# A change to a kernel

A Trainium2 kernel in Tile for eight cores. Each change is traced through the code before it is run; then its result is given, and at the end why.

## The inputs

From the reference program:

~~~python
kernel_name = 'mk_flamingo_gated_d1_seqx_r4_95759a'
_drawn_inputs = setup_float32
def setup_float32(seed: int=0):
    np.random.seed(seed)
    _w = jnp.asarray
    def _rec_inputs():
        import jax
        import jax.numpy as jnp
        _rk = jax.random.key(0)
        x = 7.22e-05 + 1 * jax.random.normal(jax.random.fold_in(_rk, 1), (16, 128, 512), jnp.float32)
        _lenS = 128 - jax.random.randint(jax.random.fold_in(_rk, 7), (16,), 0, max(1, 128 // 4) + 1, jnp.int32)
        _lenS2 = 128 - jax.random.randint(jax.random.fold_in(_rk, 8), (16,), 0, max(1, 128 // 4) + 1, jnp.int32)
        _ctx_2048P = jax.random.normal(jax.random.fold_in(_rk, 11), (16, 16, 512), jnp.float32)
        _ctx_2048c = jax.random.dirichlet(jax.random.fold_in(_rk, 511), 0.3 * jnp.ones((16,), jnp.float32), (16, 128))
        _ctx_2048t = jnp.einsum('bsk,bkd->bsd', _ctx_2048c, _ctx_2048P)
        _ctx_2048t = _ctx_2048t * jax.lax.rsqrt(jnp.mean(jnp.square(_ctx_2048t)) + 1e-12) * 0.953939
        ctx_2048 = 4.13588e-05 + 0.999923 * (_ctx_2048t + 0.3 * jax.random.normal(jax.random.fold_in(_rk, 611), (16, 128, 512), jnp.float32))
        _g = jax.random.normal(jax.random.fold_in(_rk, 9001), (2, 1), jnp.float32)
        _g = jnp.sign(_g) * jnp.maximum(jnp.abs(_g), 1.0) + (_g == 0) * 1.0
        g_xattn = _g[0]
        g_ffn = _g[1]
        return (x, ctx_2048, g_xattn, g_ffn)
    x, ctx_2048, g_xattn, g_ffn = _rec_inputs()
    def _L0_xattn_setup():
        import jax, jax.numpy as jnp
        import numpy as np
        N_HEAD = 8
        key = jax.random.key(0)
        k1, k2, k3 = jax.random.split(key, 3)
        b, d, m = (4, 256, 512)
        c, n = (256, 512)
        q = jax.random.normal(k1, (b, d, m), dtype=jnp.float32)
        k = jax.random.normal(k2, (d // d * b, d, n), dtype=jnp.float32).reshape(b, d, n)
        v = jax.random.normal(k3, (b, c, n), dtype=jnp.float32)
        return {'q': q, 'k': k, 'v': v}
    _L0_xattn_all = _L0_xattn_setup()
    _L0_xattn_in = {k: v for k, v in _L0_xattn_all.items() if k in ()}
    del _L0_xattn_all
    def _L0_ffn_setup():
        import jax, jax.numpy as jnp
        import numpy as np
        B, S, H, E = (4, 512, 512, 8)
        key = jax.random.key(0)
        k_x, k_wg, k_w, k_b = jax.random.split(key, 4)
        x = jax.random.normal(k_x, (B, S, H), dtype=jnp.float32)
        wg = jax.random.normal(k_wg, (H, E), dtype=jnp.float32) * (1.0 / np.sqrt(H))
        W = jax.random.normal(k_w, (E, H, H), dtype=jnp.float32) * (1.0 / np.sqrt(H))
        b = jax.random.normal(k_b, (E, H), dtype=jnp.float32) * 0.01
        return {'x': x, 'wg': wg, 'W': W, 'b': b}
    _L0_ffn_all = _L0_ffn_setup()
    _L0_ffn_in = {k: v for k, v in _L0_ffn_all.items() if k in ('wg', 'W', 'b')}
    del _L0_ffn_all
    return {'x': x, 'ctx_2048': ctx_2048, 'g_xattn': g_xattn, 'g_ffn': g_ffn, 'L0_ffn_wg': _L0_ffn_in['wg'], 'L0_ffn_W': _L0_ffn_in['W'], 'L0_ffn_b': _L0_ffn_in['b']}
def setup_float32(seed=0):
    import zlib
    import numpy as np
    out = dict(_drawn_inputs(seed))
    spreads = {}
    factors = {'L0_ffn_b': 8.0}
    for name, (base, spread) in spreads.items():
        noise = np.random.default_rng([zlib.crc32(name.encode()), seed]).standard_normal(out[name].shape)
        drawn = base * np.exp(spread * noise) if base else spread * noise
        out[name] = jnp.asarray(drawn.astype(out[name].dtype))
    for name, factor in factors.items():
        out[name] = (out[name] * factor).astype(out[name].dtype)
    return out
def setup_inputs():
    return {k: jnp.asarray(v).astype(jnp.bfloat16) for k, v in setup_float32(0).items()}
~~~

## The kernel

This version passes the check below.

~~~python
import math
import concourse.bass as bass
from concourse import mybir
from concourse.masks import make_identity
ALU = mybir.AluOpType
ACTF = mybir.ActivationFunctionType
AX = mybir.AxisListType
BF = mybir.dt.bfloat16
F32 = mybir.dt.float32
U32 = mybir.dt.uint32
GROUPS = [list(range(8))]
SHARD = ("core_a", "core_b", "hbm")
def input_shard_spec():
    return {
        "x": (SHARD, None, None),
        "ctx_2048": (SHARD, None, None),
        "L0_ffn_W": (SHARD, None, None),
    }
def kernel(tc, ins, outs):
    nc = tc.nc
    x, ctx = ins["x"], ins["ctx_2048"]
    W, wg, bias = ins["L0_ffn_W"], ins["L0_ffn_wg"], ins["L0_ffn_b"]
    gx, gf = ins["g_xattn"], ins["g_ffn"]
    out = outs[0]
    V, G, S, T = nc.vector, nc.gpsimd, nc.scalar, nc.tensor
    with (
        tc.sbuf_pool(name="const", bufs=1) as cp,
        tc.sbuf_pool(name="work", bufs=2) as wp,
        tc.sbuf_pool(name="probs", bufs=3) as pp,
        tc.psum_pool(name="ps_s3", bufs=1) as ps3,
        tc.psum_pool(name="ps_s2", bufs=1) as ps2,
        tc.psum_pool(name="ps_a", bufs=1) as psa,
        tc.psum_pool(name="ps_o", bufs=1) as pso,
        tc.psum_pool(name="ps_x", bufs=1) as psx,
    ):
        x0 = [cp.tile([128, 512], BF, name=f"x0{b}") for b in range(2)]
        kk = [cp.tile([128, 512], BF, name=f"kk{b}") for b in range(2)]
        wsb = cp.tile([128, 4, 512], BF, name="wsb")
        wgs = cp.tile([128, 4, 8], BF, name="wgs")
        bsb = cp.tile([40, 512], BF, name="bsb")
        th_in = cp.tile([128, 2], BF, name="th_in")
        th = cp.tile([128, 2], F32, name="th")
        nc.sync.dma_start(out=x0[0][:], in_=x[0])
        S.dma_start(out=kk[0][:], in_=ctx[0])
        nc.sync.dma_start(out=wsb[:], in_=W[0].rearrange("(c p) h -> p c h", p=128))
        S.dma_start(out=x0[1][:], in_=x[1])
        S.dma_start(out=kk[1][:], in_=ctx[1])
        nc.sync.dma_start(out=wgs[:], in_=wg.rearrange("(c p) e -> p c e", p=128))
        nc.sync.dma_start(out=bsb[32:40, :], in_=bias[:, :])
        nc.sync.dma_start(out=th_in[:, 0:1], in_=gx[None, :].to_broadcast([128, 1]))
        xT = [cp.tile([128, 4, 128], BF, name=f"xT{b}") for b in range(2)]
        vT = [cp.tile([128, 4, 8, 17], BF, name=f"vT{b}") for b in range(2)]
        qh = [[cp.tile([128, 512], BF, name=f"qh{b}{p}") for p in range(2)] for b in range(2)]
        dummy = cp.tile([128, 1], F32, name="dummy")
        pidx = cp.tile([128, 1], mybir.dt.int32, name="pidx")
        par_i = cp.tile([128, 1], mybir.dt.int32, name="par_i")
        mpar = cp.tile([128, 2], F32, name="mpar")
        nhalf = cp.tile([128, 1], F32, name="nhalf")
        ident = cp.tile([128, 128], BF, name="ident")
        avg = cp.tile([128, 128], BF, name="avg")
        sel = cp.tile([8, 8, 128], BF, name="sel")
        ebase = cp.tile([128, 1], F32, name="ebase")
        iota8 = cp.tile([128, 8], F32, name="iota8")
        def consts():
            V.memset(dummy[:], 0.0)
            S.activation(dummy[:], dummy[:], ACTF.Exp)
            G.iota(pidx[:], pattern=[[0, 1]], base=0, channel_multiplier=1)
            G.memset(nhalf[:], -0.5)
            make_identity(nc, ident[:])
            for b in range(2):
                V.memset(vT[b][:, :, :, 16:17], 1.0)
            V.memset(avg[:], 1.0 / 512)
            V.memset(ebase[:], math.e)
            V.tensor_scalar(par_i[:], pidx[:], 4, 1, ALU.logical_shift_right, ALU.bitwise_and)
            V.tensor_copy(mpar[:, 1:2], par_i[:])
            V.tensor_scalar(mpar[:, 0:1], mpar[:, 1:2], -1.0, 1.0, ALU.mult, ALU.add)
        def consts2():
            G.iota(
                iota8[:], pattern=[[1, 8]], base=0, channel_multiplier=0, allow_small_or_imprecise_dtypes=True
            )
            G.memset(sel[:], 0.0)
            G.affine_select(
                out=sel[:], in_=sel[:], pattern=[[-1, 8], [0, 128]], compare_op=ALU.not_equal,
                fill=1.0, base=0, channel_multiplier=1,
            )
            G.dma_start(out=th_in[:, 1:2], in_=gf[None, :].to_broadcast([128, 1]))
        def rstd_of(dst, var_ap, n):
            ve = wp.tile([128, 1], F32, name="ve")
            V.tensor_scalar(ve[:n], var_ap, 1e-5, None, ALU.add)
            G.tensor_tensor(dst, ve[:n], nhalf[:n], ALU.pow)
        stat = {}
        def prep(b):
            st = wp.tile([128, 6], F32, name="bnst")
            V.bn_stats(st[:], x0[b][:])
            ag = cp.tile([128, 2], F32, name=f"bnag{b}")
            V.bn_aggr(ag[:], st[:])
            rs = wp.tile([128, 1], F32, name="rs")
            rstd_of(rs[:], ag[:, 1:2], 128)
            rm = cp.tile([128, 2], F32, name=f"rm{b}")
            V.tensor_scalar(rm[:], mpar[:], rs[:], None, ALU.mult)
            stat[b] = (ag, rm)
        def prep_q(b, p):
            ag, rm = stat[b]
            V.tensor_scalar(qh[b][p][:], x0[b][:], ag[:, 0:1], rm[:, p : p + 1], ALU.subtract, ALU.mult)
        def tr_v(b):
            tv = psx.tile([128, 4, 128], BF, name="xx")
            for c in range(4):
                T.transpose(tv[:, c], kk[b][:, c * 128 : (c + 1) * 128], ident[:])
            V.tensor_copy(vT[b][:, :, :, 0:16], tv[:].rearrange("p c (h r) -> p c h r", h=8))
        def tr_x(b):
            tx = psx.tile([128, 4, 128], BF, name="xx")
            for c in range(4):
                T.transpose(tx[:, c], x0[b][:, c * 128 : (c + 1) * 128], ident[:])
            V.tensor_copy(xT[b][:], tx[:])
        wT = cp.tile([128, 4, 512], BF, name="wT")
        wall = cp.tile([128, 8, 2048], BF, name="wall")
        def w_tr(c):
            tw = psx.tile([128, 512], BF, name="xx")
            for o in range(4):
                T.transpose(tw[:, o * 128 : (o + 1) * 128], wsb[:, o, c * 128 : (c + 1) * 128], ident[:])
            V.tensor_copy(wT[:, c], tw[:])
        def w_gather():
            with tc.collective(replica_groups=GROUPS, shared_outs=[wall[:]], sems=1) as cc:
                inc = cc.remote_dma_broadcast_einops(
                    wall[:], wT[:].rearrange("p c o -> p (c o)"), remote_sem=cc.sems[0], repeat="R p f -> S p R f"
                )
                cc.wait_inc(cc.sems[0], inc, acquire=[wall[:]])
        items = [(2 * b + p, c, j) for b in range(2) for p in range(2) for c in range(4) for j in range(4)]
        units, i = [], 0
        while i < 64:
            n = 3 if len(units) % 2 == 0 else 2
            units.append(items[i : i + n])
            i += n
        acc = {}
        def qk_exp(u):
            its = units[u]
            n = 3 if u % 2 == 0 else 2
            sp = (ps3 if u % 2 == 0 else ps2).tile([128, n, 512], F32, name=f"s{n}")
            for k, (g, c, j) in enumerate(its):
                b, p = g // 2, g % 2
                T.matmul(
                    sp[:, k], lhsT=kk[b][32 * j : 32 * j + 32, c * 128 : (c + 1) * 128],
                    rhs=qh[b][p][32 * j : 32 * j + 32, :], start=True, stop=True,
                )
            pr = pp.tile([128, n, 512], BF, name=f"p{n}")
            S.activation(pr[:, : len(its)], sp[:, : len(its)], ACTF.Exp, scale=0.25)
            return pr
        def pv(pr, k, g, c, j):
            b, p = g // 2, g % 2
            if c == 0 and j == 0:
                acc[g] = psa.tile([128, 4, 4, 17], F32, name="acc")
            for mc in range(4):
                T.matmul(
                    acc[g][:, mc, j], lhsT=pr[:, k, mc * 128 : (mc + 1) * 128], rhs=vT[b][:, c, 2 * j + p],
                    start=(c == 0 and j == 0 and mc == 0), stop=(c == 3 and j == 3 and mc == 3),
                    skip_group_check=True,
                )
        def act_tiles(nm, dt):
            return [cp.tile([128, 4, 128], dt, name=f"{nm}{b}") for b in range(2)]
        x1T, x1b = act_tiles("x1T", F32), act_tiles("x1b", BF)
        xh, xl, sq = act_tiles("xh", BF), act_tiles("xl", BF), act_tiles("sq", BF)
        def part(t, p):
            return t[:].rearrange("p a (j q r) -> p q a j r", j=4, q=2)[:, p]
        def post_attn(g):
            b, p = g // 2, g % 2
            a = acc[g]
            rec = wp.tile([128, 4, 4], F32, name="rec")
            V.reciprocal(rec[:], a[:, :, :, 16])
            at = wp.tile([128, 4, 4, 16], F32, name="at")
            V.scalar_tensor_tensor(
                at[:].rearrange("p a j r -> p (a j) r"), a[:, :, :, 0:16].rearrange("p a j r -> p (a j) r"),
                th[:, 0:1], rec[:].rearrange("p a j -> p (a j)").unsqueeze(2).to_broadcast([128, 16, 16]),
                ALU.mult, ALU.mult,
            )
            V.tensor_tensor(part(x1T[b], p), at[:], part(xT[b], p), ALU.add)
            V.tensor_copy(part(x1b[b], p), part(x1T[b], p))
        def center(g):
            b, p = g // 2, g % 2
            m = psx.tile([128, 4, 16], F32, name="xx")
            for mc in range(4):
                T.matmul(m[:], lhsT=avg[:], rhs=part(x1b[b], p)[:, mc], start=mc == 0, stop=mc == 3)
            xc = wp.tile([128, 4, 4, 16], F32, name="xc")
            V.tensor_tensor(xc[:], part(x1T[b], p), m[:].unsqueeze(1).to_broadcast([128, 4, 4, 16]), ALU.subtract)
            V.tensor_copy(part(xh[b], p), xc[:])
            V.tensor_tensor(part(xl[b], p), xc[:], part(xh[b], p), ALU.subtract)
            V.tensor_tensor(part(sq[b], p), part(xh[b], p), part(xh[b], p), ALU.mult)
        def ffn(b):
            n = 128
            tail = b == 1
            center(2 * b + 1)
            yield 150, 1700, False
            lg = psx.tile([n, 9], F32, name="xx")
            for mc in range(4):
                T.matmul(lg[:, 0:8], lhsT=xh[b][:, mc], rhs=wgs[:, mc], start=mc == 0, stop=False, skip_group_check=True)
                T.matmul(lg[:, 0:8], lhsT=xl[b][:, mc], rhs=wgs[:, mc], start=False, stop=False, skip_group_check=True)
            for mc in range(4):
                T.matmul(lg[:, 8:9], lhsT=sq[b][:, mc], rhs=avg[:, 0:1], start=False, stop=mc == 3, skip_group_check=True)
            rs = wp.tile([n, 1], F32, name="rs2")
            rstd_of(rs[:], lg[:, 8:9], n)
            ls = wp.tile([n, 8], F32, name="ls")
            V.tensor_copy(ls[:], lg[:, 0:8])
            mx = wp.tile([n, 8], F32, name="mx")
            V.max(mx[:], ls[:])
            mi = wp.tile([n, 8], U32, name="mi")
            V.max_index(mi[:], mx[:], ls[:])
            mif = wp.tile([n, 1], F32, name="mif")
            V.tensor_copy(mif[:], mi[:, 0:1])
            ex = wp.tile([n, 8], F32, name="ex")
            sm = wp.tile([n, 1], F32, name="sm")
            if tail:
                nm = wp.tile([n, 1], F32, name="nm")
                V.tensor_scalar(nm[:], mx[:, 0:1], rs[:], -1.0, ALU.mult, ALU.mult)
                S.activation(ex[:], ls[:], ACTF.Exp, bias=nm[:], scale=rs[:], accum_out=sm[:])
            else:
                df = wp.tile([n, 8], F32, name="df")
                V.tensor_scalar(df[:], ls[:], mx[:, 0:1], rs[:], ALU.subtract, ALU.mult)
                G.tensor_tensor(ex[:], ebase[:n].to_broadcast([n, 8]), df[:], ALU.pow)
                V.reduce_sum(sm[:], ex[:], axis=AX.X)
            gt = wp.tile([n, 1], F32, name="gt")
            V.reciprocal(gt[:], sm[:])
            V.tensor_tensor(gt[:], gt[:], th[:n, 1:2], ALU.mult)
            cc = wp.tile([n, 40], BF, name="cc")
            V.memset(cc[:], 0.0)
            V.tensor_scalar(cc[:, 32:40], iota8[:n], mif[:], gt[:], ALU.is_equal, ALU.mult)
            V.tensor_scalar(cc[:, 0:8], cc[:, 32:40], rs[:], None, ALU.mult)
            yield 350, 2500, False
            ct = psx.tile([40, n], BF, name="xx")
            T.transpose(ct[:], cc[:], ident[:n, :n])
            cs = wp.tile([40, n], BF, name="cs")
            V.tensor_copy(cs[:], ct[:])
            yield 80, 400, False
            xm = wp.tile([128, 8, 4, n], BF, name="xm")
            def masks(h):
                mp = psx.tile([128, 4, n], F32, name="xx")
                for e in range(4):
                    T.matmul(mp[:, e], lhsT=sel[:, h * 4 + e], rhs=cs[0:8], start=True, stop=True)
                ms = wp.tile([128, 4, n], BF, name="ms")
                if tail:
                    S.copy(ms[:], mp[:])
                else:
                    V.tensor_copy(ms[:], mp[:])
                for e in range(4):
                    V.tensor_tensor(
                        xm[:, h * 4 + e], xh[b][:], ms[:, e].unsqueeze(1).to_broadcast([128, 4, n]), ALU.mult
                    )
            masks(0)
            yield 400, 900, False
            ov = out.rearrange("(r b) t f -> b t r f", b=2)[b]
            pieces = [(0, 512)] if b == 0 else [(0, 384), (384, 512)]
            ys = []
            for lo, hi in pieces:
                f = hi - lo
                if not tail:
                    o = pso.tile([128, 512], F32, name="o")
                elif lo == 0:
                    o = ps2.tile([128, 2, 512], F32, name="s2")[:, 0, 0:f]
                else:
                    o = ps3.tile([128, 3, 512], F32, name="s3")[:, 0, 0:f]
                for mc in range(lo // 128, hi // 128):
                    T.matmul(
                        o[:, mc * 128 - lo : mc * 128 - lo + 128], lhsT=x1b[b][:, mc], rhs=ident[:],
                        start=mc == lo // 128, stop=False, skip_group_check=True,
                    )
                T.matmul(
                    o[:, 0:f], lhsT=cs[32:40], rhs=bsb[32:40, lo:hi], start=False, stop=False, skip_group_check=True
                )
                if lo == 0:
                    yield 700, 500, False
                    masks(1)
                    yield 400, 0, True
                for e in range(8):
                    for mc in range(4):
                        T.matmul(
                            o[:, 0:f], lhsT=xm[:, e, mc], rhs=wall[:, e, mc * 512 + lo : mc * 512 + hi],
                            start=False, stop=e == 7 and mc == 3, skip_group_check=True,
                        )
                        yield f * 0.52 + 16, 0, True
                y = cp.tile([128, f], BF, name=f"y{b}{lo}")
                if tail:
                    hf = f // 2
                    S.copy(y[:, 0:hf], o[:, 0:hf])
                    V.tensor_copy(y[:, hf:f], o[:, hf:f])
                else:
                    V.tensor_copy(y[:], o[:, 0:f])
                ys.append((y, lo, hi))
            evs = [cp.tile([128, 8, hi - lo], BF, name=f"ev{b}{lo}") for _, lo, hi in ys]
            with tc.collective(replica_groups=GROUPS, shared_outs=[ev[:] for ev in evs], sems=len(ys)) as cc2:
                incs = [
                    cc2.remote_dma_broadcast_einops(ev[:], y[:], remote_sem=sem, repeat="R p f -> S p R f")
                    for ev, (y, lo, hi), sem in zip(evs, ys, cc2.sems)
                ]
                for ev, (y, lo, hi), sem, inc in zip(evs, ys, cc2.sems, incs):
                    cc2.wait_inc(sem, inc, acquire=[ev[:]])
                    nc.sync.dma_start(out=ov[:, :, lo:hi], in_=ev[:])
            yield 0, 0, True
        class Task:
            def __init__(self, gen, ready):
                self.gen, self.ready, self.bulk = gen, ready, False
        def once(fn, cost):
            fn()
            yield cost, 0, False
        back = []
        def step_back(t, bulk_ok):
            for task in list(back):
                if task.ready > t or (task.bulk and not bulk_ok):
                    continue
                try:
                    cost, delay, task.bulk = next(task.gen)
                except StopIteration:
                    back.remove(task)
                    return 0.0
                task.ready = t + cost + delay
                return cost
            return None
        PE, ACT, DVE, POOL = (
            mybir.EngineType.PE, mybir.EngineType.Activation, mybir.EngineType.DVE, mybir.EngineType.Pool,
        )
        nu = len(units)
        prs, pend, exp_end = {}, [], {}
        state = {"pe": 0.0, "hold": 0.0}
        def add(fn, cost, ready):
            back.append(Task(once(fn, cost), ready))
        def qk_step(u):
            warm = any(t.bulk for t in back)
            prs[u] = qk_exp(u)
            state["pe"] += 480 if warm else 645
            exp_end[u] = max(exp_end.get(u - 1, 0.0), state["pe"] + 200) + len(units[u]) * 427 + 50
        def pv_step():
            while pend:
                pr, k, it = pend[0]
                if it[1] == 0 and it[2] == 0 and state["pe"] < state["hold"]:
                    break
                pend.pop(0)
                pv(pr, k, *it)
                state["pe"] += 105
                if it[1] == 3 and it[2] == 3:
                    g = it[0]
                    post_attn(g)
                    state["hold"] = state["pe"] + 800
                    if g % 2 == 0:
                        add(lambda: center(g), 150, state["pe"] + (1700 if g == 0 else 6500))
                    else:
                        back.append(Task(ffn(g // 2), state["pe"] + 1700))
        def settle():
            while back:
                for task in back:
                    task.ready = 0.0
                state["pe"] += step_back(state["pe"], True)
        def fill(until, least):
            n = 0
            while back and (state["pe"] + 100 < until or n < least):
                c = step_back(state["pe"], True)
                if c is None:
                    if least and not any(t.bulk for t in back):
                        least = 0
                    if state["pe"] + 100 >= until:
                        break
                    state["pe"] += 50
                else:
                    n += c > 0
                    state["pe"] += c
        def unit_step(u):
            if u > 0:
                bulk = any(t.bulk for t in back)
                fill(exp_end.get(u - 1, exp_end[min(u - 1, nu - 1)]), 1 if bulk else 0)
                state["pe"] = max(state["pe"], exp_end[u - 1] + 150 if u <= nu else 0)
            if u + 1 < nu:
                qk_step(u + 1)
            if u == 4:
                S.activation(th[:], th_in[:], ACTF.Tanh)
            if 1 <= u <= nu:
                pend.extend((prs[u - 1], k, it) for k, it in enumerate(units[u - 1]))
            pv_step()
        def w_chain():
            for c in range(4):
                w_tr(c)
                yield 430, 700, False
            w_gather()
            yield 0, 0, False
        def late_prep():
            prep(1)
            for p in range(2):
                prep_q(1, p)
        with tc.manual_schedule(engines={PE, ACT, DVE, POOL}):
            consts()
            prep(0)
            prep_q(0, 0)
            tr_v(0)
            qk_step(0)
            unit_step(0)
            consts2()
            back.append(Task(w_chain(), 0))
            add(lambda: (prep_q(0, 1), late_prep()), 0, 1500)
            add(lambda: tr_x(0), 430, 4500)
            for u in range(1, 6):
                unit_step(u)
            settle()
        with tc.manual_schedule(engines={PE, ACT}):
            add(lambda: tr_v(1), 430, 8000)
            add(lambda: tr_x(1), 430, 10000)
            for u in range(6, nu + 1):
                unit_step(u)
            while pend:
                state["pe"] = max(state["pe"], state["hold"])
                pv_step()
            while back:
                c = step_back(state["pe"], True)
                state["pe"] += 50 if c is None else c
~~~

## The check

Each version is built for the chip and then run in the instruction-level simulator with its race detector on. The run must end, and the outputs must be finite and agree with the reference within bounds. A version can fail by a data race, a semaphore race, a deadlock, NaN or inf, wrong values, a read of memory that it has not written, or a refusal by the build. The simulator fills memory that was never written with NaN and refuses most reads of bytes that still belong to an earlier tile. Tile gives a tile its slot at its first write; tiles of one tag take their slots in the order in which the code first writes them, while other ready work may be reordered; a deadlock over slots is found when the kernel is built.

## Change 1, to the kernel above

~~~diff
--- before.py
+++ after.py
@@ -1,4 +1,3 @@
-import math
 import concourse.bass as bass
 from concourse import mybir
 from concourse.masks import make_identity
@@ -59,7 +58,6 @@
         ident = cp.tile([128, 128], BF, name="ident")
         avg = cp.tile([128, 128], BF, name="avg")
         sel = cp.tile([8, 8, 128], BF, name="sel")
-        ebase = cp.tile([128, 1], F32, name="ebase")
         iota8 = cp.tile([128, 8], F32, name="iota8")
         def consts():
             V.memset(dummy[:], 0.0)
@@ -70,7 +68,6 @@
             for b in range(2):
                 V.memset(vT[b][:, :, :, 16:17], 1.0)
             V.memset(avg[:], 1.0 / 512)
-            V.memset(ebase[:], math.e)
             V.tensor_scalar(par_i[:], pidx[:], 4, 1, ALU.logical_shift_right, ALU.bitwise_and)
             V.tensor_copy(mpar[:, 1:2], par_i[:])
             V.tensor_scalar(mpar[:, 0:1], mpar[:, 1:2], -1.0, 1.0, ALU.mult, ALU.add)
@@ -207,15 +204,9 @@
             V.tensor_copy(mif[:], mi[:, 0:1])
             ex = wp.tile([n, 8], F32, name="ex")
             sm = wp.tile([n, 1], F32, name="sm")
-            if tail:
-                nm = wp.tile([n, 1], F32, name="nm")
-                V.tensor_scalar(nm[:], mx[:, 0:1], rs[:], -1.0, ALU.mult, ALU.mult)
-                S.activation(ex[:], ls[:], ACTF.Exp, bias=nm[:], scale=rs[:], accum_out=sm[:])
-            else:
-                df = wp.tile([n, 8], F32, name="df")
-                V.tensor_scalar(df[:], ls[:], mx[:, 0:1], rs[:], ALU.subtract, ALU.mult)
-                G.tensor_tensor(ex[:], ebase[:n].to_broadcast([n, 8]), df[:], ALU.pow)
-                V.reduce_sum(sm[:], ex[:], axis=AX.X)
+            nm = wp.tile([n, 1], F32, name="nm")
+            V.tensor_scalar(nm[:], mx[:, 0:1], rs[:], -1.0, ALU.mult, ALU.mult)
+            S.activation(ex[:], ls[:], ACTF.Exp, bias=nm[:], scale=rs[:], accum_out=sm[:])
             gt = wp.tile([n, 1], F32, name="gt")
             V.reciprocal(gt[:], sm[:])
             V.tensor_tensor(gt[:], gt[:], th[:n, 1:2], ALU.mult)
@@ -246,10 +237,11 @@
             masks(0)
             yield 400, 900, False
             ov = out.rearrange("(r b) t f -> b t r f", b=2)[b]
-            pieces = [(0, 512)] if b == 0 else [(0, 384), (384, 512)]
+            pieces = [(0, 512)] if b == 0 else [(0, 256), (256, 512)]
             ys = []
             for lo, hi in pieces:
                 f = hi - lo
+                state["heat"] = False
                 if not tail:
                     o = pso.tile([128, 512], F32, name="o")
                 elif lo == 0:
@@ -301,7 +293,7 @@
             yield cost, 0, False
         back = []
         def step_back(t, bulk_ok):
-            for task in list(back):
+            for task in sorted(back, key=lambda q: q.bulk):
                 if task.ready > t or (task.bulk and not bulk_ok):
                     continue
                 try:
@@ -323,7 +315,7 @@
         def qk_step(u):
             warm = any(t.bulk for t in back)
             prs[u] = qk_exp(u)
-            state["pe"] += 480 if warm else 645
+            state["pe"] += 480 if warm or state.get("heat") else 645
             exp_end[u] = max(exp_end.get(u - 1, 0.0), state["pe"] + 200) + len(units[u]) * 427 + 50
         def pv_step():
             while pend:
@@ -332,7 +324,7 @@
                     break
                 pend.pop(0)
                 pv(pr, k, *it)
-                state["pe"] += 105
+                state["pe"] += 100
                 if it[1] == 3 and it[2] == 3:
                     g = it[0]
                     post_attn(g)
@@ -341,6 +333,7 @@
                         add(lambda: center(g), 150, state["pe"] + (1700 if g == 0 else 6500))
                     else:
                         back.append(Task(ffn(g // 2), state["pe"] + 1700))
+                        state["heat"] = g == 1
         def settle():
             while back:
                 for task in back:
@@ -348,20 +341,25 @@
                 state["pe"] += step_back(state["pe"], True)
         def fill(until, least):
             n = 0
-            while back and (state["pe"] + 100 < until or n < least):
-                c = step_back(state["pe"], True)
+            while True:
+                c = step_back(state["pe"], state["pe"] + 100 < until or n < least)
                 if c is None:
-                    if least and not any(t.bulk for t in back):
-                        least = 0
                     if state["pe"] + 100 >= until:
                         break
                     state["pe"] += 50
                 else:
                     n += c > 0
                     state["pe"] += c
+        warm = pso.tile([128, 512], F32, name="o")
+        def heat(n):
+            for _ in range(n):
+                T.matmul(warm[:], lhsT=wT[:, 0, 0:128], rhs=wT[:, 0], start=True, stop=True)
         def unit_step(u):
             if u > 0:
                 bulk = any(t.bulk for t in back)
+                if state.get("heat", 0) and not bulk:
+                    heat(1 + u % 2)
+                    state["pe"] += 300
                 fill(exp_end.get(u - 1, exp_end[min(u - 1, nu - 1)]), 1 if bulk else 0)
                 state["pe"] = max(state["pe"], exp_end[u - 1] + 150 if u <= nu else 0)
             if u + 1 < nu:
~~~

### Trace

1. The hunks, in order.
 - `import math`, `ebase` and its memset go: one SBUF constant.
 - In `ffn`, both batches take the branch with `nm` and `S.activation(... accum_out=sm[:])`. The tag `df`, the Pool `pow` and the `reduce_sum` go.
 - `pieces` for batch 1 becomes (0,256),(256,512). `state["heat"] = False` enters the piece loop. Names `y1256` and `ev1256` replace `y1384` and `ev1384`.
 - `step_back` visits non-bulk tasks first.
 - The time model in `qk_step` and `pv_step` changes, and `state["heat"] = g == 1` is set.
 - `fill` loops until nothing is ready and the time is reached.
 - New PSUM tile `warm`, pool `pso`, tag `o`, and `heat(n)`, which writes it from `wT`.
 - `unit_step` calls `heat`.

2. Removed names. Does anything still use `ebase` or `math`? Their only uses were the memset and `ebase[:n].to_broadcast([n, 8])`, both gone. `nhalf`, which `rstd_of` needs, stays in `consts()`.

3. The softmax in `ffn(0)`. `nm = mx*rs*-1`, then `exp(rs*ls + nm)`, which equals e^((ls-mx)*rs), the old value. `accum_out` writes `sm`, [128,1], in place of the reduction. All operands are F32 in SBUF, with bias and scale as [128,1], legal on ScalarE per the Trainium skill's page "ScalarE: Activation LUTs". Tag `nm` now has two users over two slots.
 ACT is hand-ordered in the second block. Can this Exp block a later unit's Exp for ever? It waits for VectorE and Pool results of `lg`, whose matmuls stand earlier in PE's code order. Those depend on `center(1)` and `center(0)`, also earlier. No dependency points forward, so ACT only stalls.

4. The tag `o`, with `bufs=1`. Writers: `T.matmul(warm[:], ...)` and ffn(0)'s `o`. If a `warm` write came after the first write of `o`, the slot could never be handed over cleanly. When is `heat` called? `state.get("heat", 0) and not bulk` needs True, and only `state["heat"] = g == 1` sets it, in `pv_step`, at the last item of g=1 (item 31), the same place that appends `ffn(0)`. Units hold 3,2,3,2 items; after 12 units there are 30, so item 31 lies in unit 12, taken in `unit_step(13)`. Heat can start at `unit_step(14)`, with 1 + 14%2 = 1 matmul, then 2 at 15, and so on.
 ffn(0) later reaches `for lo, hi in pieces`, runs `state["heat"] = False` and only afterwards calls `pso.tile(... name="o")`. At g=3 the assignment gives False again, so no call follows. All `warm` writes precede `o` in PE order, and the release of `warm` waits only for them. Batch 1 never takes `o`. The hand-over closes.

5. Operands of `heat`. `wT[:, 0, 0:128]` is [128,128] and `wT[:, 0]` [128,512], BF; the output is 512 fp32, one 2 KiB bank. Is `wT` written? `w_tr(c)` copies all of `wT[:, c]`, and `settle()` empties `back` before unit 6, so the `w_chain` copies are traced before any heat at unit 14. The broadcast also only reads `wT`; these two reads of `wT` do not conflict. Nothing reads `warm`. Its repeated writes come from one engine, and the Trainium skill's "PSUM — Partial Sum Buffer" states that matmuls complete in program order. Then ffn(0)'s first matmul into `o` has `start` true, clearing the bank's bits, so no warm product enters the sum.
 PSUM banks: 3+2+1+1+1 = 8, unchanged. In `qk_step`, `warm` is a local boolean and does not touch the tile.

6. The reordering in `step_back`. Could `ffn(1)` read `xh[1]` before `center(2)` has written its half? `center(2)` becomes ready at T2+6500; `ffn(1)` at T3+1700. Between T2 and T3 lie 16 items, whose modelled Exp time is at least 16*427 = 6832, and `state["pe"]` is lifted to `exp_end[u-1] + 150`. So 6500 passes before T3, and `center(2)` also stands earlier in the stably sorted list; previously a bulk ffn(0) could stand in front of it. For batch 0, `center(0)` is ready 1700 after T0, likewise ahead of ffn(0).

7. Can ffn(1) now overtake ffn(0) and exhaust two-slot tags? Both use `xm`, `cs`, `cc`, `ls` once each, within two slots. `ms` has four tiles, each freed by its VectorE multiplies. Tag `xx` tiles are written and evacuated within one step, so an interleaved step does not hold one open. ffn(0)'s accumulation in `o` has a bank of its own. Once both are bulk, the stable sort serves ffn(0) first; the order is the same on every core.

8. `fill`. Does it terminate? A None adds 50 until `pe + 100 >= until`, then breaks; a step consumes a finite generator, and StopIteration returns 0.0 and removes the task. With `back` empty, the None path ends it. Ready non-bulk tasks now run even past `until`, hence no later. The critical ones are `prep_q(0, 1)` (ready 1500, needed by `qk_step(6)` whose items are 15,16,17), `tr_v(1)` (8000) and `tr_x(1)` (10000). g=2 begins at item 32; 32*427 is already 13664, so `vT[1]` is written first, and `xT[1]` before `post_attn(2)`. In `settle`, `ready = 0.0` keeps the result from being None.

9. Pieces of batch 1. lo=0: mc 0,1, columns 0:128 and 128:256 of a bank in tag `s2`. lo=256: range(2,4), columns mc*128-256 = 0 and 128, in tag `s3`; `start` is true at mc=2. Expert slices run mc*512+lo to +hi: the last is 3*512+256 to 2048, in bounds. Bias columns are lo:hi. Every Exp that used s2 and s3 precedes, since ffn(1) is appended at item 63.
 Halves are 128 wide; ACT and VectorE read the same bank, and Tile serialises a same-bank pair. `ev` widths total 512, as 384+128 did. Two semaphores serve two pieces, and the output columns are disjoint.

10. Weighing. No step leads to a failure. The riskiest new access is `warm` in the single slot of tag `o`; `state["heat"] = False`, set before ffn(0) creates `o`, closes it. The forecast is a pass, with residual doubt over the hand-ordered ACT queue.

Verdict before the run: it passes the check (chance of passing: 86 in 100).

### Result

The version passed the check.

## Why change 1 passed

A near version deadlocked:

~~~text
concourse.bass_interp.DeadlockException: Deadlock detected!
Tile o_730 (needed by I-731, InstMatmult from kernel.py::251) is waiting for a slot of tag 'o' (without tag= or offset=, a tile's tag is its name) of pool 'ps_o' (bufs=1); all of that tag's slots are held by o_164.
If the tiles on a line above must be live at the same time, raise bufs= for their tag or give some of them another tag.
Core 0, ins I-732, InstMatmult from kernel.py::251 deadlocked waiting for instruction I-731, InstMatmult from kernel.py::251 to start in instruction I-732
[cut]
~~~

From that version to this one:

~~~diff
--- before.py
+++ after.py
@@ -242,4 +242,5 @@
             for lo, hi in pieces:
                 f = hi - lo
+                state["heat"] = False
                 if not tail:
                     o = pso.tile([128, 512], F32, name="o")
~~~

The pass hangs on the single slot of pool `ps_o`, tag `o`, shared by `warm` and ffn(0)'s accumulator. `heat` writes `warm` while `state["heat"]` is true and no task is bulk. In the passing version `state["heat"] = False` runs in the same generator step, just before `o = pso.tile([128, 512], F32, name="o")`, and `state["heat"] = g == 1` is False at g=3, so every `warm` matmul stands before ffn(0)'s first write in PE's hand-fixed order. The slot can then be released.

The near version differs by that one line. There the flag stays true after ffn(0) has begun `o`, and the step ending in `yield 700, 500, False` leaves the task not bulk, and it is ready again only 1200 after its start, past the end of that `fill`, so the next `unit_step` calls `heat` before `yield 400, 0, True`. That `warm` write sits on PE behind ffn(0)'s first matmul, which waits for a slot that `warm` keeps until its last access: a cycle. The message shows it: o_730 needs the slot of 'o' "held by o_164" (`warm`, the only other tile of that tag), and I-732 waits for I-731 to start. The rule comes from the message and the code: bufs=1 cannot hold a tile whose later writes are ordered behind the tile that waits for its slot.

On a chip. No chip run of this version is shown, and a pass in the simulator leaves that open.

The trace in hindsight. The forecast was right. Step 4 decided it: it placed the flag's reset before the first write of `o` and the last `warm` write ahead of it.

Step 6, "So 6500 passes before T3", is not established: 16*427 plus 7*50 gives 7182 for units 19 to 25, but T2 already carries its own `qk_step` (480 or 645) and 300 for three `pv` items, and T3 only 100. Counted from the end of that `qk_step`, T2 is 300 on and T3 at least 200 + 14*427 + 6*50 + 250 = 6728 on, so a gap of only 6428 is sure. The order holds anyway, since ffn(1) is ready at T3+1700, after T2+6500.

The run settles step 10's doubt over the hand-ordered ACT queue, in the simulator.

To carry over. When a dummy-work tile is added to a single-slot PSUM tag under a hand-fixed engine order, check that the flag gating its writes is cleared before the next tile of that tag is first written.
